# A change to a kernel

A Trainium2 kernel in raw Bass. Each change is traced through the code before it is run; then its result is given, and at the end why.

## The inputs

From the reference program:

~~~python
kernel_name = 'mk_hybrid_d1_jaxref_r4_156df9'
~~~

The reference program's inputs, by name, type and shape:

~~~text
L0_attn_a_x: float32 [2, 2048, 256]
L0_attn_a_Wq: float32 [16, 256, 16]
L0_attn_a_Wk: float32 [16, 256, 16]
L0_attn_a_Wv: float32 [16, 256, 16]
L0_attn_b_in_proj_w: float32 [8, 1024, 256]
L0_attn_b_conv_w: float32 [8, 512, 1, 4]
L0_attn_b_conv_b: float32 [8, 512]
L0_attn_b_out_proj_w: float32 [8, 256, 512]
L0_attn_b_router_w1: float32 [128, 256]
L0_attn_b_router_w2: float32 [8, 128]
L0_ffn_weight: float32 [256, 256]
~~~

## The kernel

This version passes the check below. Parts that the changes do not touch are left out, as marked.

~~~python
from contextlib import ExitStack
import numpy as np
import concourse.bass as bass
from concourse import mybir
F32 = mybir.dt.float32
F32R = mybir.dt.float32r
BF16 = mybir.dt.bfloat16
F16 = mybir.dt.float16
ALU = mybir.AluOpType
ACT = mybir.ActivationFunctionType
AX = mybir.AxisListType
P = 128
# ... lines 13 to 15 left out
SBLK = TOK // 512
# ... lines 17 to 63 left out
        self.normed, self.transposed, self.set = sem("norm_normed"), sem("norm_transposed"), sem("norm_set")
# ... lines 65 to 68 left out
class Norm:
# ... lines 70 to 123 left out
    def apply(self, eng, i, on_act=False):
        self.apply_ready(eng, i)
        for t in range(4):
            ins = self.apply_tile(eng, i, t, on_act)
        ins.then_inc(self.b.normed, 1)
# ... lines 129 to 187 left out
    by = env["raw_taps"][:, par] if job < X_JOBS else ones
# ... lines 189 to 195 left out
def phase_project(nc, env, consts, x, wq_t, wk_t, wv_t, wf_t, qk_parts):
    with ExitStack() as ctx:
# ... lines 198 to 218 left out
        norm = Norm(env, "pj", 0)
# ... lines 220 to 222 left out
        with nc.Block() as block:
# ... lines 224 to 250 left out
            def _(act):
                act.wait_ge(loaded_w, 48)
                act.activation(w_hi[:], w_raw[:], ACT.Copy).then_inc(w_hi_done, 1)
                norm.apply(act, 0, True)
                norm.high(act, 0)
                norm.apply(act, 1, True)
# ... lines 257 to 264 left out
                for i in range(SBLK):
# ... lines 266 to 274 left out
                    if i + 2 < SBLK:
                        norm.apply(act, i + 2, True)
# ... lines 277 to 368 left out
NORM_AHEAD = {66: [("moments", 0, 0), ("moments", 0, 1)], 67: [("moments", 0, 2), ("moments", 0, 3), ("root", 0, 0, 4)],
              68: [("moments", 0, 4), ("moments", 0, 5)], 69: [("moments", 0, 6), ("root", 0, 4, 3)],
              72: [("apply", 0, 0)], 74: [("apply", 0, 1)]}
# ... lines 372 to 381 left out
    out, pending, wait = [], None, 0
# ... lines 383 to 428 left out
        before = 2 if mine else 3
# ... lines 430 to 445 left out
def phase_attention(nc, env, qk_parts, max_rows, following, win_t, wout_t, taps_t):
    with ExitStack() as ctx:
# ... lines 448 to 498 left out
        with nc.Block() as block:
# ... lines 500 to 692 left out
            def _(dve):
# ... lines 694 to 697 left out
                    dve.tensor_reduce(mx[:, q % 2, qt, 2 * pair:2 * pair + 2, ch], ps_m[:, slot, :, 0:width],
                                      AX.X, ALU.max).then_inc(slot_read, 1)
                def negate(q, made):
                    dve.wait_ge(slot_read, made)
                    dve.tensor_reduce(nm[:], mx[:, q % 2, :, :, 0:q + 1], AX.X, ALU.max, negate=True)\
                       .then_inc(negated, 1)
                def fetch(slot, n, made):
                    dve.wait_ge(slot_made, made + 1)
                    dve.wait_ge(placed, n + 1)
                    dve.tensor_copy(lift_row[QK_ROWS:S_ROWS, :], slot_b[slot][QK_ROWS:S_ROWS, :]).then_inc(slot_read, 1)
                def place(b, q, made):
                    dve.wait_ge(slot_read, made)
                    dve.tensor_copy(qb[b][QK_ROWS:S_ROWS, :, q * 512:(q + 1) * 512],
                                    lift_row[QK_ROWS:S_ROWS, :].unsqueeze(1).to_broadcast([MAX_ROWS, GRP, 512]))\
                       .then_inc(placed, 1)
                dve.sem_inc(placed, 1)
                k = n = through = 0
                for step in first_prologue:
                    kind, b, q = step[:3]
                    if kind == "max":
                        max_step(step, k % 2, k)
                    elif kind == "negate":
                        negate(q, k)
                    elif kind == "lift":
                        fetch(k % 2, n, k)
                        n += 1
                        through = k + 1
                    elif kind == "place":
                        place(b, q, through)
                    k += kind in SLOT_KINDS
                def turn(g, order, n_pro=n_pro, pro_lifts=pro_lifts):
                    k = n_lift = n_turn = through = 0
                    for step in order:
                        kind, b, q = step[:3]
                        made = g * n_slot + n_pro + k
                        tile0 = b * KTILES + q * 4
                        if kind == "max":
                            max_step(step, k % 2, made)
                        elif kind == "moments":
                            dve.wait_ge(added, g * n_block + q + 1)
                            following.moments(dve, q)
                        elif kind == "apply":
                            following.apply(dve, q)
                        elif kind == "negate":
                            negate(q, made)
                        elif kind == "lift":
                            fetch(k % 2, g * n_block + pro_lifts + n_lift, made)
                            n_lift += 1
                            through = k + 1
                        elif kind == "place":
                            place(b, q, g * n_slot + n_pro + through)
                        elif kind == "turn":
                            dve.wait_ge(slot_made, made + 1)
                            link = Chain(dve, turn_chain, g * n_block + n_turn)
                            o = ps_m[:, k % 2, 0].rearrange("p (t h d) -> p t h d", t=4, h=GRP)
                            link(dve.reciprocal(rden[:], o[:, :, :, DH]))
                            dve.tensor_tensor(gain[:], o[:, :, :, 0:DH],
                                              rden[:].unsqueeze(3).to_broadcast([P, 4, GRP, DH]), ALU.mult)\
                               .then_inc(slot_read, 1)
                            through = k + 1
                            n_turn += 1
                        elif kind == "add":
                            dve.wait_ge(slot_read, g * n_slot + n_pro + through)
                            r = res[:, tile0:tile0 + 4, bass.ts(g, GRP * DH)]
                            dve.tensor_tensor(r, r, gain[:].rearrange("p t h d -> p t (h d)"), ALU.add).then_inc(added, 1)
                        k += kind in SLOT_KINDS
                turn(0, first_order, first_pro, first_lifts)
                for g in range(1, NGRP - 1):
                    turn(g, loop_order)
                turn(NGRP - 1, final_order)
def load_expert(sp, env, e, conv_b):
    par = e % 2
    buf, loaded = env["w_buf"], env["w_loaded"][par]
    n = W_COLS // W_PIECES
    for k in range(W_PIECES):
        sp.dma_start(buf[:, par, k * n:(k + 1) * n].bitcast(F32), env["wexp"][e, :, k * n:(k + 1) * n])\
          .then_inc(loaded, 16)
    sp.dma_start(env["b_buf"][:, par], conv_b[e:e + 1].to_broadcast([P, INNER])).then_inc(loaded, 16)
def fetch_rows(pool, env, b):
    got, rows_g = env["got"], env["rows_g"]
# ... lines 778 to 783 stand in the diff
    with ExitStack() as ctx:
        def sb(n, shape, dt=F32):
            return ctx.enter_context(nc.sbuf_tensor("rt_" + n, shape, dt))
        def ps(n, shape):
            return ctx.enter_context(nc.psum_tensor("rt_" + n, shape, F32))
        def sem(n):
            return env["sem"]("rt_" + n)
        ident, ones, res = env["ident"], env["ones"], env["res"]
        w_tern, scale = env["w_tern"], env["scale"]
        w1_raw = sb("w1_raw", [P, KC, RH])
        w1_hi = sb("w1_hi", [P, KC, RH], F32R)
        w1_lo = sb("w1_lo", [P, KC, RH], F32R)
        w2 = sb("w2", [P, EXPERTS])
        above, ones_b = sb("above", [P, P], BF16), sb("ones_b", [P, P], BF16)
        tiles_before = sb("tiles_before", [P, 2, TILES * EXPERTS + TOTALS], BF16)
        counts = sb("counts", [P, 2, P], BF16)
        zrow = sb("zrow", [P, EMB])
        rh = sb("rh", [P, 2, 512])
        lg = sb("lg", [P, TILES, EXPERTS])
        ex = env["ex"]
        idx = sb("idx", [P, TILES, EXPERTS])
        cand = sb("cand", [P, TILES, EXPERTS])
        pick = sb("pick", [P, PICKS, TILES, EXPERTS], BF16)
        both = sb("both", [P, TILES, EXPERTS])
        wide2 = rh[:, 0].rearrange("p (k t e) -> p k t e", k=PICKS, e=EXPERTS)
        m0, m1, m2 = sb("m0", [P, TILES]), sb("m1", [P, TILES]), sb("m2", [P, TILES])
        few = sb("few", [P, 3, EXPERTS])
        few_i = sb("few_i", [P, 2, EXPERTS], mybir.dt.int32)
        later, fewer = sb("later", [P, EXPERTS, EXPERTS]), sb("fewer", [P, EXPERTS, EXPERTS])
        blocks, base, incl = few[:, 0], few[:, 1], few[:, 2]
        pos = sb("pos", [P, TILES, EXPERTS])
        at = sb("at", [P, ROWS])
        spent = cand[:].bitcast(mybir.dt.int32).rearrange("p t e -> p (t e)")
        at_i = spent[:, 0:2 * ROWS].rearrange("p (k n) -> p k n", k=2)
        tok_i = spent[:, 0:2 * BLK_COLS].rearrange("p (k n) -> p k n", k=2)
        slot, blk, token = sb("slot", [P, ROWS], F16), sb("blk", [P, ROWS], F16), sb("token", [P, ROWS], F16)
        cols = sb("cols", [P, P, CHUNK], F16)
        numbers = sb("numbers", [P, BLK_COLS])
        spare = sb("spare", [P, 1])
        on_slot = env["got"][:].bitcast(F16).rearrange("p a (n r) -> p a n r", r=CHUNK)
        on_blk = sb("on_blk", [P, 2, BLK_COLS, CHUNK], F16)
        listed = sb("listed", [P, 6, BLK_COLS])
        owner = sb("owner", [P, BLK_COLS, EXPERTS])
        own = sb("own", [P, BLK_COLS])
        own_i = sb("own_i", [P, BLK_COLS], mybir.dt.int32)
        rows_g, rows_w, rows_s = env["rows_g"], env["rows_w"], env["rows_s"]
        need, side, upto, final = env["need"], env["side"], env["upto"], env["final"]
        last_i = sb("last_i", [P, SBLK], mybir.dt.int32)
        loaded, w1_hi_done, w1_lo_done = sem("loaded"), sem("w1_hi"), sem("w1_lo")
        made, added, silu_done, logit = sem("made"), sem("added"), sem("silu"), sem("logit")
        norm.place(sb, ps, 2, made)
        ps_f = ps("ps_f", [P, 4, EMB])
        ps_r = ps("ps_r", [P, 512])
        ps_l = ps("ps_l", [P, TILES, EXPERTS])
        ps_c = norm.ps_t[:, 0, 0, 0:2 * P].rearrange("p (h n) -> p h n", h=2)
        ps_k, ps_n = norm.ps_t[:, 0, 1, 0:TILES * EXPERTS], norm.ps_t[:, 1, 0, 0:TOTALS]
        ps_s = ps_f[:, 2:4].rearrange("p a n -> p (a n)")
        shifted, exp_done = sem("shifted"), sem("exp")
        chain, idx_done, zeroed = sem("chain"), sem("idx"), sem("zeroed")
        xn_stored, res_stored, w_stored = [sem(f"xn_stored{j}") for j in range(XN_SLOTS)], env["res_stored"], env["w_stored"]
        picked, counted, counts_kept, ranked = sem("picked"), sem("counted"), sem("counts_kept"), sem("ranked")
        w_kept, chunks_made, summed, rows_listed = sem("w_kept"), sem("chunks_made"), sem("summed"), sem("rows_listed")
        chunks_used = sem("chunks_used")
        xn = env["norm"].xn
        with nc.Block() as block:
            @block.sync
            def _(sp):
                sp.dma_start(w1_raw[:], w1_t.rearrange("(c p) n -> p c n", p=P)).then_inc(loaded, 16)
                sp.dma_start(w2[:], w2_t).then_inc(loaded, 16)
                sp.dma_start(above[:], upper).then_inc(loaded, 16)
                sp.dma_start(tiles_before[:], prefix.rearrange("h p n -> p h n")).then_inc(loaded, 16)
                load_expert(sp, env, 0, conv_b)
                xn_d, res_d = env["xn_d"], env["res_d"]
                sp.wait_ge(zeroed, 1)
                for b in range(BATCH):
                    sp.dma_start(xn_d[b * (PAD + SEQ):b * (PAD + SEQ) + PAD, :], zrow[0:PAD, :]).then_inc(res_stored, 16)
                sp.dma_start(res_d[TOK:TOK + P, :], zrow[:]).then_inc(res_stored, 16)
                rv = res_d[0:TOK, :].rearrange("(n p) d -> p n d", p=P)
                for i in range(SBLK):
                    n = norm.base + SBLK + i
# ... lines 864 to 904 left out
            def _(act):
# ... lines 906 to 910 left out
                norm.apply(act, 2, True)
# ... lines 912 to 914 left out
                for n in range(2 * SBLK):
                    if n + 3 < 2 * SBLK:
# ... lines 917 to 919 left out
                        norm.apply(act, n + 3, True)
# ... lines 921 to 1088 left out
def phase_mixture(nc, env, norm, conv_b, out):
    with ExitStack() as ctx:
        def sb(n, shape, dt=F32):
            return ctx.enter_context(nc.sbuf_tensor("mx_" + n, shape, dt))
        def ps(n, shape):
            return ctx.enter_context(nc.psum_tensor("mx_" + n, shape, F32))
        def sem(n):
            return env["sem"]("mx_" + n)
        ident, w_buf, b_buf = env["ident"], env["w_buf"], env["b_buf"]
        rows_g, rows_w, rows_s = env["rows_g"], env["rows_w"], env["rows_s"]
        need, side, upto, final = env["need"], env["side"], env["upto"], env["final"]
        res_d, w_d = env["res_d"], env["w_d"].rearrange("r (p a) -> (r p) a", a=1)
        NG = 2
        got = [env["got"][:, j] for j in range(NG)]
        w_slot = [sb(f"w_slot{j}", [P, 1]) for j in range(4)]
        h_hi = sb("h_hi", [P, 2, TAPS * KC, P], F32R)
        h_lo = sb("h_lo", [P, 2, TAPS * KC, P], F32R)
        x_in = sb("x_in", [P, INNER])
        x_act, z_act = sb("x_act", [P, 2, INNER]), sb("z_act", [P, 2, INNER])
        a_hi = sb("a_hi", [P, CCH, P], F32R)
        a_lo = sb("a_lo", [P, CCH, P], F32R)
        y = [sb(f"y{j}", [P, EMB]) for j in range(2)]
        ps_xz, ps_ho = ps("ps_xz", [P, 2, 2, INNER]), ps("ps_ho", [P, 4, 512])
        ps_x, ps_z = ps_xz[:, 0], ps_xz[:, 1]
        ps_h = ps_ho[:, 0:2].rearrange("p a (n t) -> p (a n) t", t=P)
        ps_a = ps_ho[:, 2].rearrange("p (n t) -> p n t", t=P)
        ps_y = ps_ho[:, 3].rearrange("p (a n) -> p a n", a=2)
        res, w_tern, scale = env["res"], env["w_tern"], env["scale"]
        ps_f = ps_ho[:].rearrange("p (k a) (b n) -> p k (a b) n", k=2, b=2)
        made, added, stored = sem("made"), sem("added"), sem("stored")
        loaded = [sem(f"loaded{n}") for n in range(SBLK)]
        norm.place(sb, ps, 2, made, 1, ps_xz, [h[:].rearrange("p a (c t) n -> p a c (t n)", c=KC) for h in (h_hi, h_lo)])
        fetched = env["fetched"]
        w_got, w_ready, done = [sem(f"w_got{j}") for j in range(4)], sem("w_ready"), sem("done")
        turned, h_high, h_low = sem("turned"), sem("h_high"), sem("h_low")
        x_made, z_made, biased, x_silu, z_silu = sem("x_made"), sem("z_made"), sem("biased"), sem("x_silu"), sem("z_silu")
        gated, a_turned, a_high, a_low = sem("gated"), sem("a_turned"), sem("a_high"), sem("a_low")
        y_out, y_added = sem("y_out"), sem("y_added")
        with nc.Block() as block:
            @block.sync
            def _(sp):
                sp.sem_inc(done, 1)
                for e in range(EXPERTS):
                    if e > 1:
                        sp.wait_ge(done, sp.value_load(upto[0:1, e - 2:e - 1], min_val=1, max_val=NBLK + 1))
                        load_expert(sp, env, e, conv_b)
                    sp.wait_ge(env["w_loaded"][e % 2], (e // 2 + 1) * W_DMAS * 16)
                    sp.sem_inc(w_ready, 1)
                rv = res_d[0:TOK, :].rearrange("(n p) d -> p n d", p=P)
                for i in range(SBLK):
                    sp.wait_ge(y_added, sp.value_load(final[0:1, i:i + 1], min_val=16, max_val=NBLK * 16))
                    sp.dma_start(res[:, 4 * i:4 * i + 4, :], rv[:, 4 * i:4 * i + 4, :]).then_inc(loaded[i], 16)
                ov = out.rearrange("b (n p) d -> p (b n) d", p=P)
                for i in range(SBLK):
                    sp.wait_ge(added, i + 1)
                    sp.dma_start(ov[:, 4 * i:4 * i + 4, :], res[:, 4 * i:4 * i + 4, :]).then_inc(stored, 16)
                sp.wait_ge(stored, SBLK * 16)
            @block.gpsimd
            def _(pool):
                def fetch(b):
                    if b >= NG:
                        pool.wait_ge(turned, b - NG + 1)
                        fetch_rows(pool, env, b)
                    if b > 3:
                        pool.wait_ge(y_out, b - 3)
                    pool.indirect_dma_start(w_slot[b % 4][:], None, w_d,
                                            bass.IndirectOffsetOnAxis(rows_w[:, b:b + 1], 0)).then_inc(w_got[b % 4], 16)
                def spread(b):
                    pool.wait_ge(y_out, b + 1)
                    if b:
                        pool.wait_ge(y_added, b * 16)
                    pool.indirect_dma_start(res_d, bass.IndirectOffsetOnAxis(rows_s[:, b:b + 1], 0), y[b % 2][:], None,
                                            compute_op=ALU.add).then_inc(y_added, 16)
                pool.wait_ge(env["w_stored"], 16)
                for b in range(NG):
                    fetch(b)
                for b in range(NBLK):
                    if b + NG < NBLK:
                        fetch(b + NG)
                    if b > 1:
# ... lines 1169 to 1175 stand in the diff
            def _(pe):
                def turn(b):
                    pe.wait_ge(fetched[b % NG], (b // NG + 1) * 16)
                    if b:
                        pe.wait_ge(h_low, b)
                    for i in range(TAPS * KC):
                        ins = pe.transpose(ps_h[:, i], got[b % NG][:, i * P:(i + 1) * P], ident[:])
                    ins.then_inc(turned, 1)
                def product(out, h, w, col, first, last):
                    hi, lo = (w[:, bass.ds(k, PIECE)] for k in (col, col + PIECE))
                    for k, (a, z) in enumerate(((h_hi, hi), (h_hi, lo), (h_lo, hi))):
                        ins = pe.matmul(out, a[:, h[0], h[1]], z, start=first and k == 0, stop=last and k == 2)
                    return ins
                def gate_in(b, base):
                    pe.wait_ge(h_low, b + 1)
                    if b > 1:
                        pe.wait_ge(z_silu, b - 1)
                    for kc in range(KC):
                        ins = product(ps_z[:, b % 2], (b % 2, (TAPS - 1) * KC + kc), w_flat,
                                      base + (X_JOBS + kc) * 2 * PIECE, kc == 0, kc == KC - 1)
                    ins.then_inc(z_made, 1)
                def conv_in(b, base, part):
                    if b > 1 and part == 0:
                        pe.wait_ge(biased, b - 1)
                    for j in range(part * X_JOBS // 2, (part + 1) * X_JOBS // 2):
                        ins = product(ps_x[:, b % 2], (b % 2, j), w_flat, base + j * 2 * PIECE, j == 0, j == X_JOBS - 1)
                    if part == 1:
                        ins.then_inc(x_made, 1)
                def act_turn(b):
                    pe.wait_ge(gated, b + 1)
                    if b:
                        pe.wait_ge(a_low, b)
                    for c in range(CCH):
                        ins = pe.transpose(ps_a[:, c], x_act[:, b % 2, c * P:(c + 1) * P], ident[:])
                    ins.then_inc(a_turned, 1)
                def project_out(b, base):
                    pe.wait_ge(a_low, b + 1)
                    if b > 1:
                        pe.wait_ge(y_out, b - 1)
                    for c in range(CCH):
                        at = base + (X_JOBS + KC + c // 2) * 2 * PIECE + (c % 2) * EMB
                        hi, lo = (w_flat[:, bass.ds(k, EMB)] for k in (at, at + PIECE))
                        for k, (a, w) in enumerate(((a_hi, hi), (a_hi, lo), (a_lo, hi))):
                            ins = pe.matmul(ps_y[:, b % 2], a[:, c], w, start=(c == 0 and k == 0),
                                            stop=(c == CCH - 1 and k == 2))
                    ins.then_inc(done, 1)
                w_flat = w_buf[:].rearrange("p a n -> p (a n)")
                turn(0)
                base = None
                for b in range(NBLK + 1):
                    before, live = base, b < NBLK
                    if live:
                        ready = pe.value_load(need[0:1, b:b + 1], min_val=1, max_val=EXPERTS)
                        base = pe.value_load(side[0:1, b:b + 1], min_val=0, max_val=1) * W_COLS
                        pe.wait_ge(w_ready, ready)
                        gate_in(b, base)
                        conv_in(b, base, 0)
                    if b:
                        act_turn(b - 1)
                    if b + 1 < NBLK:
                        turn(b + 1)
                    if live:
                        conv_in(b, base, 1)
                    if b:
                        project_out(b - 1, before)
                pe.wait_ge(biased, NBLK)
                norm.turn(pe, 0)
                pe.wait_ge(z_silu, NBLK)
                pe.wait_ge(h_low, NBLK)
                for i in range(SBLK):
                    norm.wait_parts(pe, i)
                    if i == 1:
                        pe.wait_ge(a_low, NBLK)
                        pe.wait_ge(y_out, NBLK)
                    if i > 1:
                        pe.wait_ge(added, i - 1)
                    hi, lo = norm.xt_hi[:, i % 2], norm.xt_lo[:, i % 2]
                    for t in range(4):
                        parts = [(a, c) for c in range(KC) for a in (hi, lo)]
                        for k, (a, c) in enumerate(parts):
                            ins = pe.matmul(ps_f[:, i % 2, t], a[:, c, t * P:(t + 1) * P], w_tern[:, c],
                                            start=(k == 0), stop=(k == 2 * KC - 1))
                    ins.then_inc(made, 1)
                    for n in ((1, 2) if i == 0 else (i + 2,)):
                        if n < SBLK:
                            norm.turn(pe, n)
            @block.scalar
            def _(act):
                def high(b):
                    act.wait_ge(turned, b + 1)
                    if b > 1:
                        act.wait_ge(x_made, b - 1)
                    act.activation(h_hi[:, b % 2], ps_h, ACT.Copy).then_inc(h_high, 1)
                def evacuate(b):
                    act.wait_ge(done, b + 2)
                    act.wait_ge(w_got[b % 4], (b // 4 + 1) * 16)
                    if b > 1:
                        act.wait_ge(y_added, (b - 1) * 16)
                    act.activation(y[b % 2][:], ps_y[:, b % 2], ACT.Copy, scale=w_slot[b % 4][:, 0:1]).then_inc(y_out, 1)
                high(0)
                for b in range(NBLK + 2):
                    if 0 < b <= NBLK:
                        act.wait_ge(biased, b)
                        if b > 2:
                            act.wait_ge(a_turned, b - 2)
                        act.activation(x_act[:, (b - 1) % 2], x_in[:], ACT.Silu).then_inc(x_silu, 1)
                    if b > 1:
                        evacuate(b - 2)
                    if b < NBLK:
                        act.wait_ge(z_made, b + 1)
                        if b > 1:
                            act.wait_ge(gated, b - 1)
                        act.activation(z_act[:, b % 2], ps_z[:, b % 2], ACT.Silu).then_inc(z_silu, 1)
                    if 0 < b <= NBLK:
                        act.wait_ge(a_turned, b)
                        if b > 1:
                            act.wait_ge(done, b)
                        act.activation(a_hi[:], ps_a, ACT.Copy).then_inc(a_high, 1)
                    if b + 1 < NBLK:
                        high(b + 1)
# ... lines 1296 to 1306 stand in the diff
                    dve.wait_ge(h_high, b + 1)
                    if b > 1:
                        dve.wait_ge(x_made, b - 1)
                    dve.tensor_tensor(h_lo[:, b % 2], ps_h, h_hi[:, b % 2].bitcast(F32), ALU.subtract).then_inc(h_low, 1)
                low(0)
                for b in range(NBLK + 1):
                    if b:
                        base = dve.value_load(side[0:1, b - 1:b], min_val=0, max_val=1)
                        dve.wait_ge(x_made, b)
                        if b > 1:
                            dve.wait_ge(x_silu, b - 1)
                        bias = b_buf[:, bass.ds(base, 1), :].rearrange("p a n -> p (a n)")
                        dve.tensor_tensor(x_in[:], ps_x[:, (b - 1) % 2], bias, ALU.add).then_inc(biased, 1)
                        dve.wait_ge(x_silu, b)
                        dve.wait_ge(z_silu, b)
                        dve.tensor_tensor(x_act[:, (b - 1) % 2], x_act[:, (b - 1) % 2], z_act[:, (b - 1) % 2], ALU.mult)\
                           .then_inc(gated, 1)
                    if b:
                        dve.wait_ge(a_high, b)
                        if b > 1:
                            dve.wait_ge(done, b)
                        dve.tensor_tensor(a_lo[:], ps_a, a_hi[:].bitcast(F32), ALU.subtract).then_inc(a_low, 1)
                    if b + 1 < NBLK:
                        low(b + 1)
                for i in range(SBLK):
                    dve.wait_ge(loaded[i], 16)
# ... lines 1333 to 1338 stand in the diff
                    r = res[:, 4 * i:4 * i + 4, :]
                    dve.scalar_tensor_tensor(out=r, in0=ps_f[:, i % 2], scalar=scale[:, 0:1], in1=r,
                                             op0=ALU.mult, op1=ALU.add).then_inc(added, 1)
def transformer(nc, x, wq_t, wk_t, wv_t, win_t, taps_t, conv_b, wout_t, w1_t, w2_t, wf_t,
                identity, identity_b, mask_q, mask_k, max_rows, ones, upper, prefix, out):
    qk_parts = nc.dram_tensor("qk_parts", [2, 3, EMB, TOK], BF16, kind="Internal").ap()
    with ExitStack() as ctx:
        def keep(name, shape, dt=F32):
            return ctx.enter_context(nc.sbuf_tensor("sb_" + name, shape, dt))
        env = {"sem": lambda name: ctx.enter_context(nc.semaphore(name))}
        env["wexp"] = nc.dram_tensor("wexp", [EXPERTS, P, W_COLS], F32, kind="Internal").ap()
        env["xn_d"] = nc.dram_tensor("xn_d", [BATCH * (PAD + SEQ), EMB], F32, kind="Internal").ap()
        env["res_d"] = nc.dram_tensor("res_d", [TOK + P, EMB], F32, kind="Internal").ap()
        env["w_d"] = nc.dram_tensor("w_d", [P, TILES * EXPERTS], F32, kind="Internal").ap()
        consts = {"ident": (identity, F32, P), "ones": (ones, F32, P), "identb": (identity_b, BF16, P),
                  "mask_q": (mask_q, BF16, P), "mask_k": (mask_k, BF16, P)}
        for name, (_, dt, n) in consts.items():
            env[name] = keep(name, [P, n], dt)
        env["res"] = keep("res", [P, TILES, EMB])
        env["const_loaded"], env["const_dmas"] = env["sem"]("const_loaded"), len(consts)
        env["w_tern"], env["scale"] = keep("w_tern", [P, KC, EMB], F32R), keep("scale", [P, 1])
        env["norm"] = NormBuffers(env, keep)
        norm_mid, norm_last = Norm(env, "mid", SBLK), Norm(env, "last", 3 * SBLK)
        with ExitStack() as attention:
            def for_attention(name, shape, dt=F32):
                return attention.enter_context(nc.sbuf_tensor(name, shape, dt))
            env["v_all"] = for_attention("v_all", [P, TILES, HEADS, DH])
            for name in ("k", "q"):
                env[name] = [for_attention(f"at_{name}0", [S_ROWS, GRP, SEQ], BF16)]
            env["qk_loaded"] = [env["sem"](f"qk_loaded{b}") for b in range(BATCH)]
            env["stored"] = [env["sem"](f"qk_stored{j}") for j in range(2)]
            phase_project(nc, env, consts, x, wq_t, wk_t, wv_t, wf_t, qk_parts)
            env["raw"], env["raw_taps"] = (for_attention(n, [P, 2, PIECE]) for n in ("ex_raw", "ex_taps"))
            env["piece"] = for_attention("ex_piece", [P, PIECE])
            env["expanded"] = for_attention("ex_out", [P, 2, 2 * PIECE], F32R)
            for name in ("piece_loaded", "piece_stored"):
                env[name] = [env["sem"](f"{name}{j}") for j in range(2)]
            for name in ("piece_made", "piece_done"):
                env[name] = env["sem"](name)
            phase_attention(nc, env, qk_parts, max_rows, norm_mid, win_t, wout_t, taps_t)
        with ExitStack() as mixture:
            def for_mixture(name, shape, dt=F32):
                return mixture.enter_context(nc.sbuf_tensor(name, shape, dt))
            env["w_buf"] = for_mixture("w_buf", [P, 2, W_COLS], F32R)
            env["b_buf"] = for_mixture("b_buf", [P, 2, INNER])
            env["got"] = for_mixture("got", [P, 2, TAPS * EMB])
            env["ex"] = for_mixture("ex", [P, TILES, EXPERTS])
            env["fetched"] = [env["sem"](f"fetched{j}") for j in range(2)]
            for name in ("rows_g", "rows_w", "rows_s"):
                env[name] = for_mixture(name, [P, BLK_COLS], mybir.dt.uint32)
            for name, n in (("need", BLK_COLS), ("side", BLK_COLS), ("upto", EXPERTS), ("final", SBLK)):
                env[name] = for_mixture(name, [P, n], mybir.dt.int32)
            env["w_loaded"] = [env["sem"](f"w_loaded{j}") for j in range(2)]
            env["res_stored"], env["w_stored"] = env["sem"]("res_stored"), env["sem"]("w_stored")
            phase_middle(nc, env, norm_mid, w1_t, w2_t, upper, prefix, conv_b)
            phase_mixture(nc, env, norm_last, conv_b, out)
def kernel(L0_attn_a_x, L0_attn_a_Wq, L0_attn_a_Wk, L0_attn_a_Wv, L0_attn_b_in_proj_w, L0_attn_b_conv_w,
           L0_attn_b_conv_b, L0_attn_b_out_proj_w, L0_attn_b_router_w1, L0_attn_b_router_w2, L0_ffn_weight):
    import ml_dtypes
    import concourse.bacc as bacc
    from concourse.bass_utils import run_bass_kernel_spmd
    def heads_out(w):
        return np.ascontiguousarray(np.asarray(w).transpose(1, 0, 2).reshape(EMB, HEADS * DH))
    def t(w):
        return np.ascontiguousarray(np.swapaxes(np.asarray(w), -1, -2))
    bf16 = ml_dtypes.bfloat16
    above = np.triu(np.ones((P, P), np.float32), 1)
    before_tiles = np.zeros((TILES, EXPERTS, TILES * EXPERTS + TOTALS), np.float32)
    for tile in range(TILES):
        for e in range(EXPERTS):
            before_tiles[tile, e, (tile + 1) * EXPERTS + e:TILES * EXPERTS:EXPERTS] = 1.0
            before_tiles[tile, e, TILES * EXPERTS + e] = 1.0
        before_tiles[tile, EXPERTS - 1, TILES * EXPERTS + EXPERTS + tile // 4:] = 1.0
    before_tiles = before_tiles.reshape(2, P, TILES * EXPERTS + TOTALS)
    rows = np.zeros((3, GRP, GRP, SEQ), np.float32)
    for h in range(GRP):
        rows[:, h, h] = 1.0
    arrays = {
        "x": np.asarray(L0_attn_a_x), "wq_t": heads_out(L0_attn_a_Wq), "wk_t": heads_out(L0_attn_a_Wk),
        "wv_t": heads_out(L0_attn_a_Wv), "win_t": t(L0_attn_b_in_proj_w),
# ... lines 1419 to 1430 left out
~~~

## The check

Each version is built for the chip and then run in the instruction-level simulator with its race detector on. The run must end, and the outputs must be finite and agree with the reference within bounds. A version can fail by a data race, a semaphore race, a deadlock, NaN or inf, wrong values, a read of memory that it has not written, or a refusal by the build. The simulator fills memory that was never written with NaN and refuses most reads of bytes that still belong to an earlier tile. The race detector takes semaphore waits and drains, with what follows from them, as order. Queue order serves between TensorE's matmuls and transposes, except in the row-tile case below; on another engine it does not order a compute instruction's write after an earlier compute instruction's read, whatever the distance. It also counts as data races, when nothing orders them, two engines on one PSUM bank and 32-partition quadrant, reads included; two matmuls from different row tiles of one tiling mode into one bank and quadrant; and two Pool instructions in which different Q7 cores both read or both write the same 16 partitions, the cores being counted from each operand's start partition. A wait on an engine's compute instruction covers its earlier compute instructions. Most reads of SBUF or PSUM bytes last written under another tensor's name are refused, padding included.

## Change 1, to the kernel above

~~~diff
--- before.py
+++ after.py
@@ -778,6 +778,7 @@
     pool.indirect_dma_start(got[:, b % 2], None, env["xn_d"],
                             bass.IndirectOffsetOnAxis(rows_g[:, b:b + 1], 0)).then_inc(env["fetched"][b % 2], 16)
 ROWS = PICKS * TILES
+LAST_ON_DVE = (3, 6)
 CHUNK = 16
 TOTALS = EXPERTS + SBLK
 def phase_middle(nc, env, norm, w1_t, w2_t, upper, prefix, conv_b):
@@ -1169,7 +1170,7 @@
                         spread(b - 2)
                 for b in range(NBLK - 2, NBLK):
                     spread(b)
-                for i, n in ((0, 1), (1, 1), (2, 2), (4, 2), (6, 2)):
+                for i, n in ((0, 1), (1, 2), (3, 2), (5, 3)):
                     norm.root_of(pool, i, n)
                 pool.wait_ge(y_added, NBLK * 16)
             @block.tensor
@@ -1296,11 +1297,10 @@
                 norm.apply(act, 0, True)
                 norm.high(act, 0)
                 norm.apply(act, 1, True)
-                norm.apply(act, 2, True)
                 for i in range(1, SBLK):
                     norm.high(act, i)
-                    if i + 2 < SBLK:
-                        norm.apply(act, i + 2, True)
+                    if i + 1 < SBLK and i + 1 not in LAST_ON_DVE:
+                        norm.apply(act, i + 1, True)
             @block.vector
             def _(dve):
                 def low(b):
@@ -1333,6 +1333,8 @@
                     norm.moments(dve, i)
                 norm.low(dve, 0)
                 for i in range(SBLK):
+                    if i + 2 in LAST_ON_DVE:
+                        norm.apply(dve, i + 2)
                     if i + 1 < SBLK:
                         norm.low(dve, i + 1)
                     dve.wait_ge(made, i + 1)
~~~

### Trace

1. Hunks in order.
 - `LAST_ON_DVE = (3, 6)`: a new module constant of block indices.
 - Pool roots change from `((0,1),(1,1),(2,2),(4,2),(6,2))` to `((0,1),(1,2),(3,2),(5,3))`, touching the norm's statistics and its root semaphore.
 - ACT in phase_mixture: the prefetch `norm.apply(act, 2, True)` goes; inside the loop apply(i+2) becomes apply(i+1), skipping 3 and 6. It touches the xn slots and `normed`.
 - DVE final loop: `norm.apply(dve, i + 2)` at i=1 and i=4, ahead of `low(i+1)`. It touches the same xn slots and `normed`.

2. Is every block rooted and applied once? Pool roots cover 0; 1,2; 3,4; 5,6,7, which is eight blocks like the old list, so SBLK is 8. ACT applies 0 and 1, then 2 at i=1, none at i=2, 4 at i=3, 5 at i=4, none at i=5, 7 at i=6, none at i=7. DVE applies 3 at i=1 and 6 at i=4. Together that is 0 to 7, each once.

3. Could the root regrouping break apply's wait? The root and `apply_ready` bodies are left out. The starting points still cover each block in ascending order, and all `moments` precede the final DVE loop. No printed line shows a fault here.

4. Is apply legal on DVE? `apply(self, eng, i, on_act=False)` has a non-ACT form, and phase_attention already calls `following.apply(dve, q)`. The operand form is therefore in use on that engine.

5. Do the waits form a cycle? At DVE i=1, apply 3 needs its root, which Pool produces after its last `spread`, and presumably a free xn slot. PE issues turn(1) and turn(2) after made 1; turn(2) needs apply 2, which ACT runs after high(1), which needs turn(1). DVE has already passed low(1) and made 1. Turn(3) follows made 2, and made 2 needs low(1) and high(1), both available. No printed line makes apply 3 depend on something behind it on DVE, and a cycle does not appear.

6. `normed`: `ins.then_inc(self.b.normed, 1)` is one counter for all blocks, shared by both engines now. Before the change, every increment inside this Block came from ACT in block order, so count base+n+1 meant blocks 0 to n. Are the two engines' increments ordered now? First meeting: ACT runs high(1), then apply 2. DVE runs low(1), waits `made` 1, adds block 0, then apply 3.

7. What does DVE know before apply 3? low(1) can know at most that high(1) and turn(1) are done; apply 2 is the instruction group after high(1) on ACT. made 1 follows the block 0 matmuls, which precede turn(2) in PE order. Neither implies apply 2 has finished, or even begun. So apply 3's increment may come before, or alongside, apply 2's.

8. Does the slot wait order them? `apply_ready` is left out. A wait for the slot's previous user orders apply 3 after turn(3-k) with k slots. Attention applies blocks 0 and 1 of the middle norm before any middle turn, so k is at least 2 and apply 3 waits at most for turn(1). That does not cover apply 2. Only an explicit wait on block 2's `normed` would, and none is printed; single-engine issue gave no cause for one.

9. Consequence: blocks 0 and 1 give count 2. If DVE's apply 3 arrives first, the count is 3, which is what turn(2) must look for, and PE would transpose block 2's slot while ACT still writes it. The second site repeats this: DVE apply 6 at i=4 follows low(4) and made 4, while ACT's apply 5 follows high(4); turn(5) comes after made 4, so nothing orders 5 before 6.

10. The other direction: ACT's apply 4 follows high(3), which needs turn(3), which needs four increments, so 3 precedes 4. Apply 7 follows high(6), hence turn(6), hence seven increments. These close.

11. Weighing: coverage, legality and the wait graph hold on printed lines. The 2/3 and 5/6 pairs leave a counting wait that increments from two unordered engines can meet. The resulting unordered read and write of xn follows from that same ambiguous wait. The forecast is a semaphore race on `normed`; the remaining doubt is an unseen ordering wait inside `apply_ready`.

Verdict before the run: it fails with a semaphore race (chance of passing: 14 in 100).

### Result

The version failed with a semaphore race.

~~~text
SemaphoreRace: PE (I-35372) waits for semaphore $104 norm_normed >= 27, which can be met by Activation (I-36708) (incremented it to 27) and also by DVE (I-38719) (incremented it to 28): on hardware the wait may pass after either.
~~~

## Trying a fix

Steps 6 to 9 found this: 27 is `norm_last`'s base 24 plus three blocks; Activation's increment to 27 is apply 2, DVE's to 28 apply 3. DVE must wait for every earlier block's `normed` before applying 3 and, likewise, 6; one wait covers both.

~~~diff
--- before.py
+++ after.py
@@ -1335,4 +1335,5 @@
                 for i in range(SBLK):
                     if i + 2 in LAST_ON_DVE:
+                        dve.wait_ge(norm.b.normed, norm.base + i + 2)
                         norm.apply(dve, i + 2)
                     if i + 1 < SBLK:
~~~

DVE now waits for 27 before apply 3 and 30 before apply 6, so its increments follow those that PE's waits count; apply 4 and apply 7 already follow turn(3) and turn(6). No cycle shows: apply 2 and apply 5 need high(1) and high(4), whose DVE work precedes the new waits. What remains is the left-out `apply_ready` and root bodies, where a second fault could hide; the likely outcome is a pass. Chance of passing: 85 in 100.

The patched version passed the check.

The pass confirms that the added wait removes the race; the patched version was not run on a chip. The patch cures the fault and keeps blocks 3 and 6 on DVE. It gives up overlap between ACT's apply of 2 or 5 and DVE's apply of the next block. The one line also covers the 5 and 6 pair, which no run tested alone. No other printed place needs mending. The "must" of the try is too strict: ordering apply 3 after PE's wait for block 2, and apply 6 after its wait for block 5, would also make the increments safe.

## Why change 1 failed

The deciding rule is the check's: where every increment of the semaphore adds 1, as here, an increment that a counting wait did not count is safe only if it is ordered after that wait or after the increments that the wait counted. Before the change, ACT's issue order over all blocks of this Block gave that order.

A chip is exposed to this as well. The Trainium skill's architecture page says engines run in parallel and synchronize only through semaphores. With DVE first, PE can transpose block 2's slot before ACT has filled it. That order was not run.

The trace in hindsight. The forecast was right. Steps 6 to 9 decided it: one counter, two engines, and neither `low(1)` nor made 1 implying apply 2. The "Only" of step 8 is too strict: a wait for PE's turn of block 2 would also put apply 3 after apply 2. Steps 3, 8 and 10 rested on left-out bodies (the root, `apply_ready`, `high` and `turn`), as did the try's statement that apply 4 and apply 7 follow turn(3) and turn(6); the pass bears that statement out in the simulator. The message settles step 8's doubt, since no hidden wait orders blocks 2 and 3. The patched version keeps the new Pool roots and passes, which settles step 3 for the simulator only. The second site, blocks 5 and 6, is not named in the message, so the failing run does not show it; the patched version passes with its wait there too.

To carry over. When some iterations of a producer move to a second engine while all iterations share one counting semaphore, check that every increment, on either engine, is ordered after each wait that does not count it or after the increments which that wait counts, not merely that each iteration is produced once.
